# A change to a kernel

A Trainium2 kernel in Tile for eight cores. Each change is traced through the code before it is run; then its result is given, and at the end why.

## The inputs

From the reference program:

~~~python
kernel_name = 'mk_vit_tower_cls_d1_tok_img1024_r4_56a1a1'
~~~

The reference program's inputs, by name, type and shape, before any split over the cores:

~~~text
x: bfloat16 [8, 256, 64, 2]
cls_tok: bfloat16 [1, 1, 256]
L0_tok_log_dt: bfloat16 [256]
L0_tok_inv_A_real: bfloat16 [256, 64]
L0_tok_A_imag: bfloat16 [256, 64]
L0_tok_B_ri: bfloat16 [256, 64, 2]
L0_attn_in_proj_w: bfloat16 [1024, 256]
L0_attn_conv_w: bfloat16 [512, 1, 4]
L0_attn_conv_b: bfloat16 [512]
L0_attn_x_proj_w: bfloat16 [33, 512]
L0_attn_dt_proj_w: bfloat16 [512, 1]
L0_attn_dt_proj_b: bfloat16 [512]
L0_attn_A_log: bfloat16 [512, 16]
L0_attn_D: bfloat16 [512]
L0_attn_out_proj_w: bfloat16 [256, 512]
L0_attn_ln_gamma: bfloat16 [256]
L0_attn_ln_beta: bfloat16 [256]
L0_ffn_w_g: bfloat16 [256, 8]
L0_ffn_c_fc: bfloat16 [8, 256, 1024]
L0_ffn_c_proj: bfloat16 [8, 1024, 256]
~~~

## The kernel

This version passes the check below.

~~~python
from contextlib import ExitStack
import numpy as np
import ml_dtypes
import concourse.bass as bass
import concourse.tile as tile
from concourse import mybir
F32 = mybir.dt.float32
BF = mybir.dt.bfloat16
ALU = mybir.AluOpType
ACT = mybir.ActivationFunctionType
ALL = ("core_a", "core_b", "hbm")
GROUPS = [list(range(8))]
L = 257
CH = [(0, 65), (65, 129), (129, 193), (193, 257)]
NS = 16
PITCH = 66
CAP = 642.0
def input_shard_spec():
    return {
        "x": (None, ALL, None, None),
        "L0_tok_log_dt": (ALL,),
        "L0_tok_inv_A_real": (ALL, None),
        "L0_tok_A_imag": (ALL, None),
        "L0_tok_B_ri": (ALL, None, None),
    }
def _tables(nc):
    bf = ml_dtypes.bfloat16
    sele = np.zeros((16, 8), np.float32)
    for e in range(8):
        sele[e, e] = 1
        sele[8 + e, e] = 1
    rk = np.zeros((8, 16, 8), np.float32)
    for b in range(8):
        rk[b, :, :b] = 1
    s2 = np.zeros((16, 16), np.float32)
    for e in range(8):
        s2[e, 8 + e] = 1
    return dict(
        sele=nc.inline_tensor(sele.astype(bf), name="c_sele"),
        rk=nc.inline_tensor(rk.reshape(8, 128), name="c_rank"),
        s2=nc.inline_tensor(s2, name="c_s2"),
        iota8=nc.inline_tensor(np.broadcast_to(np.arange(8, dtype=np.float32), (128, 8)).copy(), name="c_iota8"),
    )
def kernel(tc: tile.TileContext, ins: dict, outs: list) -> None:
    with tc.manual_schedule(engines={mybir.EngineType.PE, mybir.EngineType.Activation, mybir.EngineType.DVE,
                                     mybir.EngineType.Pool, mybir.EngineType.SP}):
        _body(tc, ins, outs)
def _body(tc, ins, outs):
    nc = tc.nc
    out = outs[0]
    V, S, G, T, D = nc.vector, nc.scalar, nc.gpsimd, nc.tensor, nc.sync
    tb = _tables(nc)
    with ExitStack() as es:
        cst = es.enter_context(tc.sbuf_pool(name="cst", bufs=1))
        wrk = es.enter_context(tc.sbuf_pool(name="wrk", bufs=2))
        wp = es.enter_context(tc.sbuf_pool(name="wp", bufs=1, side="right"))
        ps2 = es.enter_context(tc.psum_pool(name="ps2", bufs=2))
        ps1 = es.enter_context(tc.psum_pool(name="ps1", bufs=1))
        fp_ = tc.sbuf_pool(name="fp", bufs=1, side="right")
        fpool = fp_.__enter__()
        kp = tc.sbuf_pool(name="kp", bufs=1)
        kpool = kp.__enter__()
        def bank(tag):
            pool = ps1 if tag in ("py", "pz") else ps2
            return pool.tile([128, 512], F32, name=tag, tag=tag)
        prm = kpool.tile([32, 257], BF, name="prm")
        xk = kpool.tile([128, 2, 128], BF, name="xk")
        S.preload_act_table_set("exp_and_others")
        D.dma_start(out=prm[:, 256:257], in_=ins["L0_tok_log_dt"][:].rearrange("(h o) -> h o", o=1))
        D.dma_start(out=prm[:, 0:64], in_=ins["L0_tok_inv_A_real"][:, :])
        S.dma_start(out=prm[:, 64:128], in_=ins["L0_tok_A_imag"][:, :])
        S.dma_start(out=xk[:], in_=ins["x"].rearrange("(j c) h n r -> (c h) j (n r)", j=2))
        D.dma_start(out=prm[:, 128:256], in_=ins["L0_tok_B_ri"][:, :, :].rearrange("h n r -> h (n r)"))
        def cw_(shape, dt, name):
            return kpool.tile(shape, dt, name=name)
        cw = cw_([128, 4, 4], BF, "cw")
        S.dma_start(out=cw[:], in_=ins["L0_attn_conv_w"][:, :, :].rearrange("(t p) o k -> p t (o k)", p=128))
        wi = cw_([128, 8, 256], BF, "wi")
        D.dma_start(out=wi[:], in_=ins["L0_attn_in_proj_w"][:, :].rearrange("(t p) d -> p t d", p=128))
        alog = cw_([128, 4, NS], BF, "alog")
        D.dma_start(out=alog[:], in_=ins["L0_attn_A_log"][:, :].rearrange("(t p) n -> p t n", p=128))
        xpw = cw_([33, 512], BF, "xpw")
        D.dma_start(out=xpw[:], in_=ins["L0_attn_x_proj_w"][:, :])
        rows = cw_([1, 3, 512], BF, "rows")
        D.dma_start(out=rows[:, 0, :], in_=ins["L0_attn_conv_b"][:].rearrange("(o d) -> o d", o=1))
        D.dma_start(out=rows[:, 1, :], in_=ins["L0_attn_dt_proj_w"][:, :].rearrange("d o -> o d"))
        D.dma_start(out=rows[:, 2, :], in_=ins["L0_attn_dt_proj_b"][:].rearrange("(o d) -> o d", o=1))
        clsr = cw_([1, 256], BF, "clsr")
        D.dma_start(out=clsr[:], in_=ins["cls_tok"][0])
        wo = cw_([128, 2, 512], BF, "wo")
        D.dma_start(out=wo[:], in_=ins["L0_attn_out_proj_w"][:, :].rearrange("(t p) d -> p t d", p=128))
        dsk = cw_([128, 4], BF, "dsk")
        D.dma_start(out=dsk[:], in_=ins["L0_attn_D"][:].rearrange("(t p) -> p t", p=128))
        gbb = cst.tile([128, 2, 256], BF, name="gbb")
        D.dma_start(out=gbb[:, 0, :], in_=ins["L0_attn_ln_gamma"][:].rearrange("(o d) -> o d", o=1).to_broadcast([128, 256]))
        D.dma_start(out=gbb[:, 1, :], in_=ins["L0_attn_ln_beta"][:].rearrange("(o d) -> o d", o=1).to_broadcast([128, 256]))
        wgb = cw_([128, 2, 8], BF, "wgb")
        D.dma_start(out=wgb[:], in_=ins["L0_ffn_w_g"][:, :].rearrange("(t p) e -> p t e", p=128))
        sele = cst.tile([16, 8], BF, name="sele")
        D.dma_start(out=sele[:], in_=tb["sele"][:])
        s2 = cst.tile([16, 16], F32, name="s2")
        D.dma_start(out=s2[:], in_=tb["s2"][:])
        iota8 = cst.tile([128, 8], F32, name="iota8")
        D.dma_start(out=iota8[:], in_=tb["iota8"][:])
        pid = nc.sync.partition_id()
        rkm = cst.tile([16, 8], F32, name="rkm")
        D.dma_start(out=rkm[:], in_=tb["rk"][bass.ds(pid, 1), :].rearrange("o (a b) -> (o a) b", b=8))
        fcw = [wp.tile([128, 2, 1024], BF, name=f"fcw{e}") for e in range(8)]
        pjw = [wp.tile([128, 8, 256], BF, name=f"pjw{e}") for e in range(8)]
        def load_expert(e):
            D.dma_start(out=fcw[e][:], in_=ins["L0_ffn_c_fc"][e].rearrange("(t p) f -> p t f", p=128))
            D.dma_start(out=pjw[e][:], in_=ins["L0_ffn_c_proj"][e].rearrange("(t p) f -> p t f", p=128))
        for e in range(2):
            load_expert(e)
        ones_f = kpool.tile([128, 128], F32, name="ones_f")
        G.memset(ones_f[:], 1.0)
        ident = cst.tile([128, 128], F32, name="ident")
        identb = cst.tile([128, 128], BF, name="identb")
        def diag(dst, src, n):
            G.affine_select(out=dst, in_=src.unsqueeze(2).to_broadcast([128, n, 128]),
                            pattern=[[0, n], [-1, 128]], compare_op=ALU.is_equal, fill=0.0,
                            base=0, channel_multiplier=1)
        diag(identb[:].unsqueeze(1), ones_f[:, 0:1], 1)
        diag(ident[:].unsqueeze(1), ones_f[:, 0:1], 1)
        eps = cst.tile([128, 1], F32, name="eps")
        G.memset(eps[:], 1e-5)
        onesr = cst.tile([1, L], BF, name="onesr")
        G.memset(onesr[:], 1.0)
        def newton(var, p, k, pool, tag, E=None):
            E = E or V
            t_ = pool.tile([128, 4], F32, name="nw" + tag, tag="nw" + tag)
            ve, y, a, hv = (t_[0:p, i:i + 1] for i in range(4))
            I32 = mybir.dt.int32
            V.tensor_scalar_add(ve, var, 1e-5)
            V.tensor_scalar(y.bitcast(I32), ve.bitcast(I32), 1, None, ALU.logical_shift_right)
            E.tensor_scalar(hv, ve, -0.5, None, ALU.mult)
            E.tensor_scalar(y.bitcast(I32), y.bitcast(I32), -1.0, float(0x5F3759DF), ALU.mult, ALU.add)
            for _ in range(2):
                E.tensor_scalar(a, hv, y, y, ALU.mult, ALU.mult)
                E.tensor_scalar(y, a, 1.5, y, ALU.add, ALU.mult)
            return y
        def kt(shape, name, dt=F32):
            return kpool.tile(shape, dt, name=name)
        cwh = kt([128, 16], "cwh")
        G.tensor_scalar_mul(cwh[:], cw[:].rearrange("p t k -> p (t k)"), 0.5)
        dconv = kt([128, 16, 128], "dconv", BF)
        for i in range(4):
            diag(dconv[:, 4 * i:4 * i + 4], cwh[:, 4 * i:4 * i + 4], 4)
        pq = bank("mm")
        pqv = pq[:, 0:80].rearrange("p (q h) -> p q h", q=5)
        srcs = [prm[:, 256:257].to_broadcast([32, 64]), prm[:, 0:64], prm[:, 64:128], prm[:, 128:256:2],
                prm[:, 129:256:2]]
        pq2 = bank("sc")
        pqw = pq2[:, 0:32].rearrange("p (q h) -> p q h", q=2)
        def params(qs, dst):
            for i, q in enumerate(qs):
                for hh in range(2):
                    o = slice(64 * hh, 64 * hh + 64)
                    T.matmul(dst[o, i, :], lhsT=srcs[q], rhs=identb[0:32, 16 * hh:16 * hh + 16], start=True, stop=True)
        params(range(3), pqv)
        et = kt([128, 2, 16], "et")
        S.activation(et[:], pqv[:, 0:2], ACT.Exp)
        params(range(3, 5), pqw)
        px = bank("mm")
        pxv = px[:, 0:256].rearrange("p (r h c) -> p r h c", r=2, h=16)
        idv = identb[:].rearrange("p (c q h) -> p q h c", c=4, q=2)
        for hh in range(2):
            o = slice(64 * hh, 64 * hh + 64)
            for j in range(2):
                for r in range(2):
                    T.matmul(pxv[o, r, :, 4 * j:4 * j + 4], lhsT=xk[:, j, r::2], rhs=idv[:, hh],
                             start=True, stop=True)
        z = kt([128, 2, 16], "z")
        V.scalar_tensor_tensor(z[:, 0], et[:, 1], -0.5, et[:, 0], ALU.mult, ALU.mult)
        V.scalar_tensor_tensor(z[:, 1], pqv[:, 2], 0.5, et[:, 0], ALU.mult, ALU.mult)
        zz = kt([128, 2, 16], "zz")
        V.tensor_mul(zz[:], z[:], z[:])
        sm = kt([128, 16], "sm")
        V.tensor_add(sm[:], zz[:, 0], zz[:, 1])
        den = kt([128, 16], "den")
        V.scalar_tensor_tensor(den[:], z[:, 0], -2.0, sm[:], ALU.mult, ALU.add)
        V.tensor_scalar_add(den[:], den[:], 1.0)
        rden = kt([128, 16], "rden")
        V.reciprocal(rden[:], den[:])
        V.tensor_scalar(sm[:], sm[:], -1.0, 1.0, ALU.mult, ALU.add)
        da = kt([128, 2, 16], "da")
        V.tensor_mul(da[:, 0], sm[:], rden[:])
        V.scalar_tensor_tensor(da[:, 1], z[:, 1], -2.0, rden[:], ALU.mult, ALU.mult)
        B2 = kt([128, 2, 16], "B2")
        S.mul(B2[:], pqw, 2.0)
        xs = kt([128, 2, 16, 8], "xs")
        S.copy(xs[:], pxv[:])
        halfI = kt([128, 128], "halfI", BF)
        S.mul(halfI[:], ident[:], 0.5)
        An = cst.tile([128, 4, NS], F32, name="An")
        S.activation(An[:], alog[:], ACT.Exp)
        dA_w = cst.tile([128, 4 * NS, 128], BF, name="dA_w")
        dD = cst.tile([128, 4, 128], BF, name="dD")
        def dA_diag(ts_):
            for t in ts_:
                diag(dA_w[:, t * NS:(t + 1) * NS], An[:, t], NS)
        hb = fpool.tile([1, 512], BF, name="hb")
        S.mul(hb[:], rows[:, 0, :], 0.5)
        dtb = fpool.tile([1, 512], BF, name="dtb")
        S.copy(dtb[:], rows[:, 2, :])
        wg = cst.tile([128, 2, 8], F32, name="wg")
        S.copy(wg[:], wgb[:])
        pk = [bank("sc"), bank("sc")]
        F32R = mybir.dt.float32r
        class Chain:
            def __init__(self, E, h0, nh, w):
                self.E, self.h0, self.nh = E, h0, nh
                self.Pl = kt([128, 2, nh, 33], "Pl" + w)
                self.Pr = kt([128, 2, nh, 64], "Pr" + w, F32R)
                self.t = kt([128, 2, 2, nh, 32], "t" + w)
                self.G01 = kt([128, 2, nh, 2, 8], "G01" + w)
                self.Gr = kt([128, 2, nh, 4, 8], "Gr" + w, F32R)
                self.t2 = kt([128, 2, 2, nh, 16], "t2" + w)
                self.hi = kt([128, 4, 2, nh], "hi" + w)
            def cmul(self, dst, src, m, n, conj=False, t=None):
                E, nh = self.E, self.nh
                t = self.t if t is None else t
                ta = t[:, 0, :, :, 0:n]
                tb_ = t[:, 1, :, :, 0:n]
                bc = lambda r: m[:, r].unsqueeze(2).unsqueeze(1).to_broadcast([128, 2, nh, n])
                E.tensor_tensor(ta, src, bc(0), ALU.mult)
                E.tensor_tensor(tb_, src, bc(1), ALU.mult)
                s0, s1 = (ALU.add, ALU.subtract) if conj else (ALU.subtract, ALU.add)
                E.tensor_tensor(dst(0), ta[:, 0], tb_[:, 1], s0)
                E.tensor_tensor(dst(1), ta[:, 1], tb_[:, 0], s1)
            def square(self, dst, src):
                E, nh = self.E, self.nh
                a, b = self.hi[:, 2], self.hi[:, 3]
                E.tensor_tensor(a, src, src[:, 0:1].to_broadcast([128, 2, nh]), ALU.mult)
                E.tensor_tensor(b[:, 0], src[:, 1], src[:, 1], ALU.mult)
                E.tensor_tensor(dst[:, 0], a[:, 0], b[:, 0], ALU.subtract)
                E.tensor_scalar_mul(dst[:, 1], a[:, 1], 2.0)
            def g0(self):
                hs_ = slice(self.h0, self.h0 + self.nh)
                self.cmul(lambda r: self.G01[:, r, :, 0, :], xs[:, :, hs_], B2[:, :, hs_], 8)
            def powers(self):
                E, P = self.E, self.Pl
                hs_ = slice(self.h0, self.h0 + self.nh)
                E.memset(P[:, 0, :, 0:1], 1.0)
                E.memset(P[:, 1, :, 0:1], 0.0)
                E.tensor_copy(P[:, :, :, 1], da[:, :, hs_])
                for k in range(5):
                    n = 1 << k
                    if k == 2:
                        self.g0()
                    self.cmul(lambda r: P[:, r, :, n + 1:2 * n + 1], P[:, :, :, 1:n + 1], P[:, :, :, n], n)
            def last(self):
                E, nh, P = self.E, self.nh, self.Pl
                t2 = self.t[:, :, :, :, 0:31]
                bc = lambda m, r, n: m[:, r].unsqueeze(2).unsqueeze(1).to_broadcast([128, 2, nh, n])
                E.tensor_tensor(t2[:, 0], P[:, :, :, 1:32], bc(P[:, :, :, 32], 0, 31), ALU.mult)
                self.square(self.hi[:, 0], P[:, :, :, 32])
                E.tensor_tensor(t2[:, 1], P[:, :, :, 1:32], bc(P[:, :, :, 32], 1, 31), ALU.mult)
                self.cmul(lambda r: self.G01[:, r, :, 1, :], self.G01[:, :, :, 0, :], self.hi[:, 0], 8, conj=True, t=self.t2)
                self.square(self.hi[:, 1], self.hi[:, 0])
                E.tensor_tensor(self.Pr[:, 0, :, 33:64], t2[:, 0, 0], t2[:, 1, 1], ALU.subtract)
                E.tensor_tensor(self.Pr[:, 1, :, 33:64], t2[:, 0, 1], t2[:, 1, 0], ALU.add)
                self.cmul(lambda r: self.Gr[:, r, :, 2:4, :].rearrange("p h a c -> p h (a c)"),
                          self.G01[:].rearrange("p r h a c -> p r h (a c)"), self.hi[:, 1], 16, conj=True, t=self.t2)
            def round_p(self):
                S.copy(self.Pr[:, :, :, 0:33], self.Pl[:])
            def round_g(self):
                S.copy(self.Gr[:, :, :, 0:2, :], self.G01[:])
            def mms(self, hh):
                for j in range(self.nh // 2):
                    hp = self.h0 // 2 + j
                    if True:
                        o = slice(64 * hh, 64 * hh + 64)
                        for r in range(2):
                            T.matmul(pk[hh][:, 64 * hp:64 * hp + 64],
                                     lhsT=self.Pr[o, r, 2 * j:2 * j + 2, :].rearrange("p h b -> p (h b)"),
                                     rhs=self.Gr[o, r, 2 * j:2 * j + 2].rearrange("p h a c -> p (h a c)"),
                                     start=(r == 0), stop=(r == 1))
        cg = Chain(G, 12, 4, "g")
        cv = Chain(V, 0, 12, "v")
        for ch in (cg, cv):
            ch.powers()
        wc = fpool.tile([128, 2, 4, 512], BF, name="wc")
        wz = fpool.tile([128, 2, 512], BF, name="wz")
        for et_ in range(4):
            for kk in range(2):
                p_ = bank("h1")
                T.matmul(p_[:], lhsT=wi[:, et_, 128 * kk:128 * kk + 128],
                         rhs=dconv[:, 4 * et_:4 * et_ + 4, :], start=True, stop=True)
                S.copy(wc[:, kk, :, 128 * et_:128 * et_ + 128], p_[:].rearrange("p (k e) -> p k e", k=4))
        for ch in (cg, cv):
            ch.round_p()
        warm = ps1.tile([128, 512], F32, name="warm", tag="pz")
        def keep_warm(k, rhs=None):
            for _ in range(k):
                if rhs is None:
                    T.matmul(warm[:], lhsT=identb[:], rhs=dconv[:, 0:4, :], start=True, stop=True)
                else:
                    T.matmul(warm[:, 0:256], lhsT=ident[:], rhs=rhs, start=True, stop=True)
        xpT = cst.tile([128, 4, 32], BF, name="xpT")
        p_ = bank("h1")
        for t in range(4):
            T.matmul(p_[:, 32 * t:32 * t + 32], lhsT=xpw[:, 128 * t:128 * t + 128],
                     rhs=identb[0:33, 1:33], start=True, stop=True)
        S.copy(xpT[:], p_[:, 0:128].rearrange("p (t m) -> p t m", t=4))
        cmp_ = fpool.tile([128, 4, 512], BF, name="cmp_")
        for t in range(4):
            p_ = bank("h1")
            T.matmul(p_[:], lhsT=xpw[0:1, 128 * t:128 * t + 128], rhs=rows[:, 1, :], start=True, stop=True)
            keep_warm(1)
            S.copy(cmp_[:, t, :], p_[:])
        for ch in (cg, cv):
            ch.last()
        for ch in (cg, cv):
            ch.round_g()
        keep_warm(4)
        tokq = cst.tile([65, 4, 2, 256], F32, name="tokq")
        xnb = fpool.tile([128, 2, L + 3], BF, name="xnb")
        G.memset(xnb[:, :, 0:3], 0.0)
        cst6 = kt([1, 6], "cst6")
        cmv = kt([1, 2], "cmv")
        V.bn_stats(cst6[:], clsr[:])
        V.bn_aggr(cmv[:], cst6[:])
        crs = newton(cmv[:, 1:2], 1, 1, kpool, "c")
        V.tensor_scalar(tokq[0:1, 0, 0], clsr[:], cmv[:, 0:1], crs, ALU.subtract, ALU.mult)
        G.tensor_tensor(tokq[0:1, 0, 1], clsr[:], gbb[0:1, 1, :], ALU.add)
        xclsb = kt([1, 256], "xclsb", BF)
        V.tensor_copy(xclsb[:], tokq[0:1, 0, 0])
        G.tensor_scalar_mul(An[:], An[:], -1.0)
        dA_diag(range(2))
        for hh in range(2):
            cv.mms(hh)
            cg.mms(hh)
        ks = kt([128, 32, 16], "ks")
        for hh in range(2):
            for q in range(2):
                o = slice(64 * q, 64 * q + 64)
                (V.tensor_copy if hh == 0 else S.copy)(
                    ks[o, :, 8 * hh:8 * hh + 8].rearrange("p ac h -> p h ac"),
                    pk[hh][o].rearrange("p (h q ac) -> p h q ac", h=8, q=2)[:, :, q])
        ptr = bank("mm")
        for a in range(4):
            T.transpose(ptr[:, 128 * a:128 * a + 128], ks[:, 8 * a:8 * a + 8].rearrange("p c h -> p (c h)"), ident[:])
        kts = kt([128, 2, 4, 64], "kts")
        for q in range(2):
            (V.tensor_copy if q == 0 else S.copy)(
                kts[:, q], ptr[:].rearrange("p (a q b) -> p q a b", a=4, q=2)[:, q])
        S.preload_act_table_set("natural_log_exp_and_others")
        p_ = bank("h1")
        for t in range(2):
            T.matmul(p_[:, t:t + 1], lhsT=xclsb[:, 128 * t:128 * t + 128], rhs=onesr[:, 0:1], start=True, stop=True)
        S.copy(xnb[:, :, 3], p_[:, 0:2])
        for kk in range(2):
            p_ = bank("h1")
            for et_ in range(4):
                T.matmul(p_[:, 128 * et_:128 * et_ + 128], lhsT=wi[:, 4 + et_, 128 * kk:128 * kk + 128],
                         rhs=halfI[:], start=True, stop=True)
            S.copy(wz[:, kk, :], p_[:])
        kall = fpool.tile([128, 2, 256], F32, name="kall")
        with tc.collective(replica_groups=GROUPS, shared_outs=[kall[:]], sems=1) as cc:
            (recv,) = cc.sems
            inc = cc.remote_dma_broadcast_einops(
                kall[:].rearrange("p q d -> p (q d)"), kts[:].rearrange("p q a b -> p (q a b)"),
                remote_sem=recv, rearrange="R (S h) f -> S (R h) f", sizes={"S": 8})
            cc.wait_inc(recv, inc, acquire=[kall[:]])
        dA_diag(range(2, 4))
        diag(dD[:], dsk[:], 4)
        keep_warm(2, kall[:, 0])
        tok = fpool.tile([128, 2, 2, 256], F32, name="tok")
        st6 = fpool.tile([128, 2, 6], F32, name="st6")
        mv = fpool.tile([128, 2, 2], F32, name="mv")
        for q in range(2):
            V.bn_stats(st6[:, q], kall[:, q])
            V.bn_aggr(mv[:, q], st6[:, q])
        rs = fpool.tile([128, 2], F32, name="rs")
        S.activation(rs[:], mv[:, :, 1], ACT.Ln, bias=eps[:])
        S.activation(rs[:], rs[:], ACT.Exp, scale=-0.5)
        S.preload_act_table_set("exp_and_others")
        for q in range(2):
            V.tensor_scalar(tok[:, q, 0], kall[:, q], mv[:, q, 0:1], rs[:, q:q + 1], ALU.subtract, ALU.mult)
        pxn = bank("mm")
        for q in range(2):
            for t in range(2):
                T.transpose(pxn[:, 256 * q + 128 * t:256 * q + 128 * t + 128],
                            tok[:, q, 0, 128 * t:128 * t + 128], ident[:])
        pxv_ = pxn[:].rearrange("p (q t k) -> p t k q", q=2, t=2)
        S.copy(xnb[:, :, 4:68].rearrange("p t (k q) -> p t k q", q=2), pxv_[:, :, 0:32])
        V.tensor_copy(xnb[:, :, 68:260].rearrange("p t (k q) -> p t k q", q=2), pxv_[:, :, 32:128])
        G.tensor_tensor(tok[:, :, 1], kall[:], gbb[:, 1:2, :].to_broadcast([128, 2, 256]), ALU.add)
        for c in range(4):
            for q in range(2):
                r0 = 1 if c == 0 else 0
                D.dma_start(out=tokq[r0 + q:r0 + q + 63:2, c], in_=tok[32 * c:32 * c + 32, q])
        kp.__exit__(None, None, None)
        sp_ = tc.sbuf_pool(name="sp", bufs=1, reuse_waits="tile")
        spool = sp_.__enter__()
        xc = cst.tile([128, 4, L], BF, name="xc")
        gz = cst.tile([128, 4, L], BF, name="gz")
        dt = cst.tile([128, 4, L], BF, name="dt")
        u = cst.tile([128, 4, L], BF, name="u")
        xd = cst.tile([32, L], BF, name="xd")
        def group_banks(n, tags=("h1", "h1")):
            k = 512 // n
            if k >= 4:
                b = bank("h1")
                return [(b[:, n * i:n * i + n]) for i in range(4)], [(0, 4, b[:, 0:4 * n].rearrange("p (t l) -> p t l", t=4))]
            b = [bank(t_) for t_ in tags]
            return ([b[i // 2][:, n * (i % 2):n * (i % 2) + n] for i in range(4)],
                    [(2 * j, 2 * j + 2, b[j][:, 0:2 * n].rearrange("p (t l) -> p t l", t=2)) for j in range(2)])
        def front_xc(l0, l1, tanh=True):
            n = l1 - l0
            blk, grp = group_banks(n, ("pz", "h1"))
            def mms(i):
                es_ = slice(128 * i, 128 * i + 128)
                T.matmul(blk[i], lhsT=hb[:, es_], rhs=onesr[:, 0:n], start=True, stop=False)
                for k in range(4):
                    for kk in range(2):
                        T.matmul(blk[i], lhsT=wc[:, kk, k, es_], rhs=xnb[:, kk, k + l0:k + l1],
                                 start=False, stop=(k == 3 and kk == 1))
            ths = {}
            def act(j):
                a, b, g = grp[j]
                th = fpool.tile([128, b - a, n], F32, name="th", tag="th", bufs=2)
                if tanh:
                    S.activation(th[:], g, ACT.Tanh)
                else:
                    sigm(th, g)
                ths[j] = th
            def fin(j):
                a, b, g = grp[j]
                if tanh:
                    V.scalar_tensor_tensor(xc[:, a:b, l0:l1], ths[j][:], 1.0, g, ALU.add, ALU.mult)
                else:
                    V.scalar_tensor_tensor(xc[:, a:b, l0:l1], ths[j][:], 2.0, g, ALU.mult, ALU.mult)
            return mms, act, fin
        def front_dt(l0, l1):
            n = l1 - l0
            def xd_():
                p_ = bank("mm")
                for t in range(4):
                    T.matmul(p_[0:32, 0:n], lhsT=xpT[:, t], rhs=xc[:, t, l0:l1], start=(t == 0), stop=(t == 3))
                (S.copy if l0 else V.tensor_copy)(xd[:, l0:l1], p_[0:32, 0:n])
            xd_()
            blk, grp = group_banks(n)
            for i in range(4):
                ts_ = slice(128 * i, 128 * i + 128)
                T.matmul(blk[i], lhsT=dtb[:, ts_], rhs=onesr[:, 0:n], start=True, stop=False)
                for k in range(4):
                    T.matmul(blk[i], lhsT=cmp_[:, k, ts_], rhs=xc[:, k, l0:l1], start=False, stop=(k == 3))
            fin = []
            for (a, b, g) in grp:
                ab = fpool.tile([128, b - a, n], F32, name="ab", tag="th", bufs=2)
                S.activation(ab[:], g, ACT.Abs)
                S.activation(ab[:], ab[:], ACT.Exp, scale=-1.0)
                S.activation(ab[:], ab[:], ACT.Ln, bias=1.0)
                fin.append((a, b, g, ab))
            def done():
                for (a, b, g, ab) in fin:
                    V.scalar_tensor_tensor(dt[:, a:b, l0:l1], g, 0.0, ab[:], ALU.max, ALU.add)
                for (a, b, g, ab) in fin:
                    V.tensor_tensor(u[:, a:b, l0:l1], dt[:, a:b, l0:l1], xc[:, a:b, l0:l1], ALU.mult)
            return done
        def sigm(th, g):
            S.activation(th[:], g, ACT.Exp, scale=-2.0)
            S.activation(th[:], th[:], ACT.Ln, bias=1.0)
            S.activation(th[:], th[:], ACT.Exp, scale=-1.0)
        def front_z(l0, l1):
            n = l1 - l0
            blk, grp = group_banks(n)
            for i in range(4):
                for kk in range(2):
                    T.matmul(blk[i], lhsT=wz[:, kk, 128 * i:128 * i + 128], rhs=xnb[:, kk, 3 + l0:3 + l1],
                             start=(kk == 0), stop=(kk == 1))
            fin = []
            for (a, b, g) in grp:
                th = fpool.tile([128, b - a, n], F32, name="thz", tag="thz", bufs=2)
                sigm(th, g)
                fin.append((gz[:, a:b, l0:l1], th[:], g))
            def done():
                for (o_, th, g) in fin:
                    V.scalar_tensor_tensor(o_, th, 2.0, g, ALU.mult, ALU.mult)
            return done
        NB, NDB = 6, 4
        dAs = [spool.tile([128, NS, PITCH], F32, name=f"dAs{i}") for i in range(NB)]
        dBs = [spool.tile([128, NS, PITCH], BF, name=f"dBs{i}") for i in range(NDB)]
        hs = [spool.tile([128, NS, PITCH], BF, name=f"hs{i}") for i in range(5)]
        bcs = [spool.tile([128, 2, NS, PITCH], BF, name=f"bcs{i}") for i in range(2)]
        pys = {}
        scr = tc.dram_tile([3, 32, 64], BF, name="scr")
        def bc_store():
            D.dma_start(out=scr.rearrange("c r l -> r c l"), in_=xd[:, 65:257].rearrange("r (c l) -> r c l", c=3))
        def bc_load(c):
            for g in range(2):
                D.dma_start(out=bcs[c % 2][:, g, :, 2:66],
                            in_=scr[c - 1:c, 16 * g:16 * g + 16].to_broadcast([128, NS, 64]))
        def prep_bc0(g, ev):
            l0, l1 = CH[0]
            bc = bcs[0]
            for a in range(2):
                p_ = bank("sc")
                for k in range(8):
                    r_ = 16 * g + 8 * a + k
                    T.matmul(p_[:, 64 * k:64 * k + 64], lhsT=identb[0:32, r_:r_ + 1].to_broadcast([32, 128]),
                             rhs=xd[:, 1:65], start=True, stop=True)
                ev(bc[:, g, 8 * a:8 * a + 8, 2:66], p_[:].rearrange("p (n l) -> p n l", l=64))
            if g == 0:
                p_ = bank("mm")
                T.matmul(p_[:, 0:32], lhsT=xd[:, 0:1].to_broadcast([32, 128]), rhs=identb[0:32, 0:32],
                         start=True, stop=True)
                V.tensor_copy(bc[:, :, :, 1], p_[:, 0:32].rearrange("p (g n) -> p g n", g=2))
        def prep_dA(c, t):
            l0, l1 = CH[c]
            dA = dAs[(4 * c + t) % NB]
            for a in range(2):
                p_ = bank("sc")
                for k in range(8):
                    T.matmul(p_[:, 64 * k:64 * k + 64], lhsT=dA_w[:, t * NS + 8 * a + k, :],
                             rhs=dt[:, t, l1 - 64:l1], start=True, stop=True)
                S.activation(dA[:, 8 * a:8 * a + 8, 2:66], p_[:].rearrange("p (n l) -> p n l", l=64), ACT.Exp)
        def prep_dB(c, t, E=G):
            l0, l1 = CH[c]
            q0 = l1 - 64
            dB, bc = dBs[(4 * c + t) % NDB], bcs[c % 2]
            E.tensor_tensor(dB[:, :, 2:66], u[:, t, q0:l1].unsqueeze(1).to_broadcast([128, NS, 64]),
                            bc[:, 0, :, 2:66], ALU.mult)
            if c == 0:
                E.tensor_tensor(dB[:, :, 1:2], u[:, t, 0:1].unsqueeze(1).to_broadcast([128, NS, 1]),
                                bc[:, 0, :, 1:2], ALU.mult)
        def carry(c, t):
            if c:
                s_ = 4 * c + t
                G.tensor_copy(dBs[s_ % NDB][:, :, 1:2], hs[(s_ - 4) % 5][:, :, 65:66])
        chs = {}
        def scan(c, t):
            s_ = 4 * c + t
            flat = lambda x: x[:].rearrange("p a b -> p (a b)")
            h, bc = hs[s_ % 5], bcs[c % 2]
            V.tensor_tensor_scan(flat(h), flat(dAs[s_ % NB]), flat(dBs[s_ % NDB]), 0.0, ALU.mult, ALU.add)
        def cmulh(c, t):
            s_ = 4 * c + t
            h, bc = hs[s_ % 5], bcs[c % 2]
            chh = wrk.tile([128, NS, 66], BF, name="chh")
            V.tensor_tensor(chh[:, :, 2:66], h[:, :, 2:66], bc[:, 1, :, 2:66], ALU.mult)
            if c == 0:
                V.tensor_tensor(chh[:, :, 1:2], h[:, :, 1:2], bc[:, 1, :, 1:2], ALU.mult)
            chs[s_] = chh
        def reduce_n(c, t):
            l0, l1 = CH[c]
            n = l1 - l0
            if t == 0:
                pys[c] = bank("py")
            o_ = pys[c][:, n * t:n * t + n]
            chh = chs.pop(4 * c + t)
            T.matmul(o_, lhsT=dD[:, t, :], rhs=xc[:, t, l0:l1], start=True, stop=False)
            for k in range(NS):
                T.matmul(o_, lhsT=identb[:], rhs=chh[:, k, (1 if c == 0 else 2):66], start=False, stop=(k == NS - 1))
        st = {}
        def tail1(c):
            l0, l1 = CH[c]
            n = l1 - l0
            yg = wrk.tile([128, 4, n], BF, name="yg", tag="yg")
            V.tensor_tensor(yg[:], pys[c][:, 0:4 * n].rearrange("p (t l) -> p t l", t=4), gz[:, :, l0:l1], ALU.mult)
            po = bank("mm")
            T.matmul(po[0:n, 0:256], lhsT=ident[0:n, 0:n], rhs=tokq[0:n, c, 0], start=True, stop=False)
            for t in range(4):
                T.matmul(po[0:n, 0:256], lhsT=yg[:, t], rhs=woT[:, t, :], start=False, stop=(t == 3))
            st[c] = po
        def tail2a(c, E):
            l0, l1 = CH[c]
            n = l1 - l0
            po = st[c]
            s6 = wrk.tile([65, 6], F32, name="s6", tag="s6")
            m2 = wrk.tile([65, 2], F32, name="m2", tag="m2")
            V.bn_stats(s6[0:n], po[0:n, 0:256])
            V.bn_aggr(m2[0:n], s6[0:n])
            st[c] = (po, m2, newton(m2[0:n, 1:2], n, 1, wrk, "t", E))
        def tail2b(c, E):
            l0, l1 = CH[c]
            n = l1 - l0
            po, m2, rs = st[c]
            tm = wrk.tile([65, 256], F32, name="tm", tag="tm")
            V.scalar_tensor_tensor(tm[0:n], po[0:n, 0:256], m2[0:n, 0:1], gbb[0:n, 0, :], ALU.subtract, ALU.mult)
            V.scalar_tensor_tensor(h2t[0:n, c], tm[0:n], rs, tokq[0:n, c, 1], ALU.mult, ALU.add)
            s6 = wrk.tile([65, 6], F32, name="s6", tag="s6")
            m2 = wrk.tile([65, 2], F32, name="m2", tag="m2")
            V.bn_stats(s6[0:n], h2t[0:n, c])
            V.bn_aggr(m2[0:n], s6[0:n])
            st[c] = (m2, newton(m2[0:n, 1:2], n, 1, wrk, "t", E))
        def tail2c(c):
            l0, l1 = CH[c]
            n = l1 - l0
            m2, rs = st[c]
            x3 = wrk.tile([65, 256], F32, name="x3", tag="x3")
            V.tensor_scalar(x3[0:n], h2t[0:n, c], m2[0:n, 0:1], rs, ALU.subtract, ALU.mult)
            p_ = bank("mm")
            for t in range(2):
                T.transpose(p_[:, n * t:n * t + n], x3[0:n, 128 * t:128 * t + 128], ident[0:n, 0:n])
            st[c] = p_
        def tail3(c, ev):
            l0, l1 = CH[c]
            n = l1 - l0
            pv = st.pop(c)[:, 0:2 * n].rearrange("p (t l) -> p t l", t=2)
            x3T = wrk.tile([128, 2, n], F32, name="x3T", tag="x3T")
            ev(x3T[:], pv)
            S.copy(xt[:, :, l0:l1], pv)
            st[c] = x3T
        def tail3l(c):
            l0, l1 = CH[c]
            n = l1 - l0
            x3T = st.pop(c)
            pl = bank("mm")
            for t in range(2):
                T.matmul(pl[0:n, 0:8], lhsT=x3T[:, t], rhs=wg[:, t], start=(t == 0), stop=(t == 1))
            st[c] = pl
        def tail3b(c, E):
            l0, l1 = CH[c]
            n = l1 - l0
            pl = st.pop(c)
            m8 = wrk.tile([65, 8], F32, name="m8")
            i8 = wrk.tile([65, 8], mybir.dt.uint32, name="i8")
            V.max_with_indices(m8[0:n], i8[0:n], pl[0:n, 0:8])
            dl = wrk.tile([65, 1], F32, name="dl")
            E.tensor_tensor(dl[0:n], m8[0:n, 1:2], m8[0:n, 0:1], ALU.subtract)
            i8f = wrk.tile([65, 2], F32, name="i8f")
            E.tensor_copy(i8f[0:n], i8[0:n, 0:2])
            st[c] = (dl, i8f)
        def tail4(c, E):
            l0, l1 = CH[c]
            n = l1 - l0
            dl, i8f = st.pop(c)
            thr_ = wrk.tile([65, 1], F32, name="thr_")
            S.activation(thr_[0:n], dl[0:n], ACT.Tanh, scale=0.5)
            pp = wrk.tile([65, 2], F32, name="pp")
            E.tensor_scalar(pp[0:n, 0:1], thr_[0:n], -0.5, 0.5, ALU.mult, ALU.add)
            E.tensor_scalar(pp[0:n, 1:2], thr_[0:n], 0.5, 0.5, ALU.mult, ALU.add)
            mwt = wrk.tile([65, 2, 16], F32, name="mwt")
            for k in range(2):
                E.tensor_scalar(mwt[0:n, 0, 8 * k:8 * k + 8], iota8[0:n], i8f[0:n, k:k + 1], None, ALU.is_equal)
                E.tensor_scalar(mwt[0:n, 1, 8 * k:8 * k + 8], iota8[0:n], i8f[0:n, k:k + 1], pp[0:n, k:k + 1],
                                ALU.is_equal, ALU.mult)
            st[c] = mwt
        def tail5(c, ev):
            l0, l1 = CH[c]
            n = l1 - l0
            mwt = st.pop(c)
            pm = bank("mm")
            for k in range(2):
                T.transpose(pm[0:16, 66 * k:66 * k + n], mwt[0:n, k, :], ident[0:n, 0:n])
            ev(mw[:, :, l0:l1], pm[0:16, 0:132].rearrange("p (k l) -> p k l", k=2)[:, :, 0:n])
        def expert(c, e):
            l0, l1 = CH[c]
            n = l1 - l0
            g_ = wrk.tile([128, 8, n], BF, name="g_", tag="g_", bufs=3)
            fs = 8 if n * 8 <= 512 else 4
            for f0 in range(0, 8, fs):
                p_ = bank("h1")
                for f in range(fs):
                    for t in range(2):
                        T.matmul(p_[:, n * f:n * f + n], lhsT=fcw[e][:, t, 128 * (f0 + f):128 * (f0 + f) + 128],
                                 rhs=xt[:, t, l0:l1], start=(t == 0), stop=(t == 1))
                S.activation(g_[:, f0:f0 + fs], p_[:, 0:fs * n].rearrange("p (f l) -> p f l", l=n), ACT.Gelu)
            gs[(c, e)] = g_
        gs, pzs = {}, {}
        def proj(c, e, store=True):
            l0, l1 = CH[c]
            n = l1 - l0
            g_ = gs.pop((c, e))
            if e % 2 == 0:
                pzs[c] = bank("pz")
            pz = pzs[c]
            for m in range(2):
                w = 2 * (e % 2) + m
                for f in range(8):
                    T.matmul(pz[:, n * w:n * w + n], lhsT=pjw[e][:, f, 128 * m:128 * m + 128], rhs=g_[:, f],
                             start=(f == 0), stop=(f == 7))
            if e % 2 == 1 and not store:
                return pz
            if e % 2 == 1:
                S.copy(Y[:, e - 1:e + 1, :, c, 0:n].rearrange("p e m l -> p (e m) l"),
                       pz[:, 0:4 * n].rearrange("p (w l) -> p w l", w=4))
        def moe(c, seq):
            for w in seq.split():
                (expert if w[0] == "f" else proj)(c, int(w[1]))
        mms0, act0, fin0 = front_xc(0, 65)
        for i in range(4):
            mms0(i)
        act0(0)
        fin0(0)
        S.preload_act_table_set("natural_log_exp_and_others")
        woT = cst.tile([128, 4, 256], BF, name="woT")
        for j in range(2):
            p_ = bank("h1")
            for t in range(2):
                for m in range(2):
                    T.matmul(p_[:, 256 * t + 128 * m:256 * t + 128 * m + 128],
                             lhsT=wo[:, m, 128 * (2 * j + t):128 * (2 * j + t) + 128], rhs=identb[:],
                             start=True, stop=True)
            S.copy(woT[:, 2 * j:2 * j + 2, :], p_[:].rearrange("p (t m) -> p t m", t=2))
        for t_ in dAs:
            G.memset(t_[:, :, 0:2], 0.0)
        for t_ in dBs:
            G.memset(t_[:, :, 0:2], 0.0)
        dt0 = front_dt(0, 65)
        prep_bc0(0, V.tensor_copy)
        mms1, act1, fin1 = front_xc(65, 257, tanh=False)
        mms1(0)
        dt0()
        prep_dA(0, 0)
        prep_dB(0, 0, V)
        prep_bc0(1, S.copy)
        prep_dA(0, 1)
        prep_dB(0, 1)
        mms1(1)
        act1(0)
        prep_dA(0, 2)
        prep_dB(0, 2)
        mms1(2)
        mms1(3)
        act1(1)
        scan(0, 0)
        cmulh(0, 0)
        prep_dA(0, 3)
        prep_dB(0, 3)
        reduce_n(0, 0)
        scan(0, 1)
        cmulh(0, 1)
        reduce_n(0, 1)
        scan(0, 2)
        fin1(0)
        fin1(1)
        cmulh(0, 2)
        dt1 = front_dt(65, 257)
        bc_store()
        bc_load(1)
        z0 = front_z(0, 65)
        reduce_n(0, 2)
        scan(0, 3)
        cmulh(0, 3)
        dt1()
        prep_dA(1, 0)
        carry(1, 0)
        prep_dB(1, 0, V)
        z0()
        reduce_n(0, 3)
        for e in range(2, 5):
            load_expert(e)
        bc_load(2)
        for e in range(5, 8):
            load_expert(e)
        for t in range(1, 3):
            prep_dA(1, t)
            carry(1, t)
            prep_dB(1, t)
            if t == 1:
                z1 = front_z(65, 257)
        for c in range(1, 4):
            p = c - 1
            q = c - 2
            scan(c, 0)
            tail1(p)
            cmulh(c, 0)
            if c == 1:
                prep_dA(1, 3)
                carry(1, 3)
                prep_dB(1, 3)
            if c == 3:
                moe(0, "p6 p7")
            if q >= 0:
                tail3l(q)
                moe(q, "f0 f1 p0 f2 p1")
            reduce_n(c, 0)
            scan(c, 1)
            tail2a(p, G)
            cmulh(c, 1)
            if q >= 0:
                moe(q, "f3 p2 f4 p3")
                tail3b(q, V)
            reduce_n(c, 1)
            if q >= 0:
                moe(q, "f5 p4")
            if c == 1:
                z1()
                fp_.__exit__(None, None, None)
                tp = es.enter_context(tc.sbuf_pool(name="tp", bufs=1, side="right", reuse_waits="tile"))
                h2t = tp.tile([65, 4, 256], F32, name="h2t")
                xt = tp.tile([128, 2, L], BF, name="xt")
                mw = tp.tile([16, 2, L], F32, name="mw")
                Y = tp.tile([128, 8, 2, 4, 66], BF, name="Y")
            scan(c, 2)
            tail2b(p, G)
            cmulh(c, 2)
            if c < 3:
                prep_dA(c + 1, 0)
                carry(c + 1, 0)
                prep_dB(c + 1, 0)
                prep_dA(c + 1, 1)
                if q >= 0:
                    moe(q, "p5")
                reduce_n(c, 2)
                carry(c + 1, 1)
                prep_dB(c + 1, 1)
                prep_dA(c + 1, 2)
                prep_dA(c + 1, 3)
            else:
                moe(q, "f6 p5")
                reduce_n(c, 2)
                tail4(0, G)
                moe(q, "f7")
                tail5(0, S.copy)
            scan(c, 3)
            tail2c(p)
            cmulh(c, 3)
            tail3(p, S.copy)
            if c < 3:
                reduce_n(c, 3)
                if q >= 0:
                    moe(q, "f6 f7")
                for t in range(2, 4):
                    carry(c + 1, t)
                    prep_dB(c + 1, t)
                if c == 1:
                    bc_load(3)
            else:
                moe(q, "p6")
                reduce_n(c, 3)
        tail1(3)
        moe(1, "p7")
        moe(2, "f0")
        tail3l(2)
        tail4(1, G)
        moe(2, "f1 p0")
        tail2a(3, V)
        tail3b(2, V)
        moe(2, "f2 p1")
        tail4(2, G)
        tail2b(3, V)
        moe(2, "f3 p2 f4 p3")
        tail5(1, S.copy)
        moe(2, "f5 p4")
        tail2c(3)
        tail5(2, S.copy)
        tail3(3, V.tensor_copy)
        moe(2, "f6 p5")
        tail3l(3)
        tail3b(3, V)
        tail4(3, V)
        moe(2, "f7 p6")
        moe(3, "f0")
        tail5(3, V.tensor_copy)
        moe(2, "p7")
        moe(3, "f1 p0")
        sp_.__exit__(None, None, None)
        ep = es.enter_context(tc.sbuf_pool(name="ep", bufs=1, reuse_waits="tile"))
        zer = ep.tile([16, L], F32, name="zer")
        G.memset(zer[:], 0.0)
        cum = ep.tile([16, L], F32, name="cum")
        V.tensor_tensor_scan(cum[:], mw[:, 0, :], zer[:], 0.0, ALU.add, ALU.add)
        cnt = cst.tile([16, 1], F32, name="cnt")
        V.tensor_copy(cnt[:], cum[:, L - 1:L])
        call = cst.tile([16, 8, 1], F32, name="call")
        with tc.collective(replica_groups=GROUPS, shared_outs=[call[:]], sems=1) as cc:
            (recv,) = cc.sems
            inc = cc.remote_dma_broadcast_einops(call[:], cnt[:], remote_sem=recv, repeat="R p f -> S p R f")
            cc.wait_inc(recv, inc, acquire=[call[:]])
        moe(3, "f2 p1")
        cm = cst.tile([16, 8], F32, name="cm")
        V.tensor_tensor(cm[:], call[:].rearrange("p r o -> p (r o)"), rkm[:], ALU.mult)
        po = bank("mm")
        T.matmul(po[0:16, 0:8], lhsT=ident[0:16, 0:16], rhs=cm[:], start=True, stop=False)
        T.matmul(po[0:16, 0:8], lhsT=s2[:], rhs=call[:].rearrange("p r o -> p (r o)"), start=False, stop=True)
        off = cst.tile([16, 1], F32, name="off")
        V.tensor_reduce(off[:], po[0:16, 0:8], mybir.AxisListType.X, ALU.add)
        thr = cst.tile([16, 1], F32, name="thr")
        V.tensor_scalar(thr[:], off[:], -1.0, CAP, ALU.mult, ALU.add)
        wk = cst.tile([16, L], BF, name="wk")
        V.scalar_tensor_tensor(wk[:], cum[:], thr[:], mw[:, 1, :], ALU.is_le, ALU.mult)
        def weights(c):
            l0, l1 = CH[c]
            n = l1 - l0
            wbc = ep.tile([128, 8, 66], BF, name="wbc", tag="wbc", bufs=4)
            for a in range(2):
                pw = bank("sc")
                for e in range(4):
                    T.matmul(pw[:, n * e:n * e + n], lhsT=sele[:, 4 * a + e:4 * a + e + 1].to_broadcast([16, 128]),
                             rhs=wk[:, l0:l1], start=True, stop=True)
                (V.tensor_copy if a == 0 else S.copy)(wbc[:, 4 * a:4 * a + 4, 0:n], pw[:, 0:4 * n].rearrange("p (e l) -> p e l", l=n))
            return wbc
        pfs = {}
        def accum(c, yw, e0, ne):
            l0, l1 = CH[c]
            n = l1 - l0
            if e0 == 0:
                pfs[c] = bank("mm")
            for m in range(2):
                for e in range(ne):
                    T.matmul(pfs[c][0:n, 128 * m:128 * m + 128], lhsT=yw[:, e, m, :], rhs=identb[:],
                             start=(e0 + e == 0 and m == 0), stop=(e0 + e == 7), skip_group_check=True)
        def combine(c, wbc, e0=0, ne=8):
            l0, l1 = CH[c]
            n = l1 - l0
            yw = ep.tile([128, ne, 2, n], BF, name="yw", tag="yw", bufs=3)
            for m in range(2):
                V.tensor_tensor(yw[:, :, m, :], Y[:, e0:e0 + ne, m, c, 0:n], wbc[:, e0:e0 + ne, 0:n], ALU.mult)
            if ne == 8:
                V.tensor_tensor(yw[:, 0:4], yw[:, 0:4], yw[:, 4:8], ALU.add)
                V.tensor_tensor(yw[:, 0:2], yw[:, 0:2], yw[:, 2:4], ALU.add)
            return yw
        def acc(c, yw, e0=0, ne=8):
            l0, l1 = CH[c]
            n = l1 - l0
            if ne == 8:
                pfs[c] = bank("mm")
                for m in range(2):
                    for e in range(2):
                        T.matmul(pfs[c][0:n, 128 * m:128 * m + 128], lhsT=yw[:, e, m, :], rhs=identb[:],
                                 start=(e == 0), stop=(e == 1))
            else:
                accum(c, yw, e0, ne)
        def proj_w(c, e, wbc):
            l0, l1 = CH[c]
            n = l1 - l0
            pz = proj(c, e, store=False)
            yw = ep.tile([128, 2, 2, n], BF, name="yw2", tag="yw2", bufs=2)
            V.tensor_tensor(yw[:], pz[:, 0:4 * n].rearrange("p (e m l) -> p e m l", e=2, m=2),
                            wbc[:, e - 1:e + 1, 0:n].unsqueeze(2).to_broadcast([128, 2, 2, n]), ALU.mult)
            return yw
        def send(c):
            l0, l1 = CH[c]
            n = l1 - l0
            fo = ep.tile([n, 256], BF, name=f"fo{c}")
            V.tensor_tensor(fo[:], pfs[c][0:n, 0:256], h2t[0:n, c], ALU.add)
            fa = ep.tile([n, 8, 256], BF, name=f"fa{c}")
            with tc.collective(replica_groups=GROUPS, shared_outs=[fa[:]], sems=1) as cc:
                (recv,) = cc.sems
                inc = cc.remote_dma_broadcast_einops(fa[:], fo[:], remote_sem=recv, repeat="R p f -> S p R f")
                cc.wait_inc(recv, inc, acquire=[fa[:]])
            D.dma_start(out=out[:, l0:l1, :].rearrange("b t d -> t b d"), in_=fa[:])
        moe(3, "f3 p2")
        ws = [weights(0), weights(1)]
        moe(3, "f4 p3")
        ws += [weights(2), weights(3)]
        y0 = combine(0, ws[0])
        moe(3, "f5 p4")
        acc(0, y0)
        send(0)
        y1 = combine(1, ws[1])
        expert(3, 6)
        y3 = combine(3, ws[3], 0, 4)
        y45 = proj_w(3, 5, ws[3])
        acc(1, y1)
        send(1)
        acc(3, y3, 0, 4)
        y2 = combine(2, ws[2])
        expert(3, 7)
        accum(3, y45, 4, 2)
        proj(3, 6)
        acc(2, y2)
        send(2)
        y67 = proj_w(3, 7, ws[3])
        accum(3, y67, 6, 2)
        send(3)
~~~

## The check

Each version is built for the chip and then run in the instruction-level simulator with its race detector on. The run must end, and the outputs must be finite and agree with the reference within bounds. A version can fail by a data race, a semaphore race, a deadlock, NaN or inf, wrong values, a read of memory that it has not written, or a refusal by the build. The simulator fills memory that was never written with NaN and refuses most reads of bytes that still belong to an earlier tile. Tile gives a tile its slot at its first write; tiles of one tag take their slots in the order in which the code first writes them, while other ready work may be reordered; a deadlock over slots is found when the kernel is built. The race detector takes semaphore waits and drains, with what follows from them, as order. Queue order serves between TensorE's matmuls and transposes, except in the row-tile case below; on another engine it does not order a compute instruction's write after an earlier compute instruction's read, whatever the distance. It also counts as data races, when nothing orders them, two engines on one PSUM bank and 32-partition quadrant, reads included; two matmuls from different row tiles of one tiling mode into one bank and quadrant; and two Pool instructions in which different Q7 cores both read or both write the same 16 partitions, the cores being counted from each operand's start partition. A wait on an engine's compute instruction covers its earlier compute instructions. Most reads of SBUF or PSUM bytes last written under another tensor's name are refused, padding included.

## Change 1, to the kernel above

~~~diff
--- before.py
+++ after.py
@@ -204,7 +204,6 @@
         dtb = fpool.tile([1, 512], BF, name="dtb")
         S.copy(dtb[:], rows[:, 2, :])
         wg = cst.tile([128, 2, 8], F32, name="wg")
-        S.copy(wg[:], wgb[:])
         pk = [bank("sc"), bank("sc")]
         F32R = mybir.dt.float32r
         class Chain:
@@ -307,13 +306,11 @@
         for t in range(4):
             p_ = bank("h1")
             T.matmul(p_[:], lhsT=xpw[0:1, 128 * t:128 * t + 128], rhs=rows[:, 1, :], start=True, stop=True)
-            keep_warm(1)
             S.copy(cmp_[:, t, :], p_[:])
         for ch in (cg, cv):
             ch.last()
         for ch in (cg, cv):
             ch.round_g()
-        keep_warm(4)
         tokq = cst.tile([65, 4, 2, 256], F32, name="tokq")
         xnb = fpool.tile([128, 2, L + 3], BF, name="xnb")
         G.memset(xnb[:, :, 0:3], 0.0)
@@ -350,6 +347,7 @@
         for t in range(2):
             T.matmul(p_[:, t:t + 1], lhsT=xclsb[:, 128 * t:128 * t + 128], rhs=onesr[:, 0:1], start=True, stop=True)
         S.copy(xnb[:, :, 3], p_[:, 0:2])
+        S.copy(wg[:], wgb[:])
         for kk in range(2):
             p_ = bank("h1")
             for et_ in range(4):
@@ -725,6 +723,8 @@
         scan(0, 1)
         cmulh(0, 1)
         reduce_n(0, 1)
+        warm = bank("sc")
+        keep_warm(4)
         scan(0, 2)
         fin1(0)
         fin1(1)
@@ -806,7 +806,6 @@
                 reduce_n(c, 2)
                 tail4(0, G)
                 moe(q, "f7")
-                tail5(0, S.copy)
             scan(c, 3)
             tail2c(p)
             cmulh(c, 3)
@@ -821,11 +820,12 @@
                 if c == 1:
                     bc_load(3)
             else:
+                reduce_n(c, 3)
                 moe(q, "p6")
-                reduce_n(c, 3)
         tail1(3)
         moe(1, "p7")
         moe(2, "f0")
+        tail5(0, S.copy)
         tail3l(2)
         tail4(1, G)
         moe(2, "f1 p0")
@@ -840,8 +840,8 @@
         tail2c(3)
         tail5(2, S.copy)
         tail3(3, V.tensor_copy)
+        tail3l(3)
         moe(2, "f6 p5")
-        tail3l(3)
         tail3b(3, V)
         tail4(3, V)
         moe(2, "f7 p6")
~~~

### Trace

1. The hunks in diff order.
 - `S.copy(wg[:], wgb[:])` moves from the setup to just after `S.copy(xnb[:, :, 3], ...)`. Buffers: `wg` (cst) and `wgb` (kpool).
 - `keep_warm(1)` (four trips) and `keep_warm(4)` go. Buffers: `warm`, tag pz, and reads of `identb` and `dconv`.
 - After `reduce_n(0, 1)`: `warm = bank("sc")` and `keep_warm(4)`. Buffers: tag sc, `identb`, and `dconv` in kpool.
 - `tail5(0, S.copy)` moves from c=3 to after `tail1(3)`, p7 and f0. It uses tag mm and writes `mw`.
 - `reduce_n(3, 3)` and `p6` swap (tags py and pz).
 - `tail3l(3)` goes ahead of `f6 p5` (tag mm).

2. `wg`: does anything read it before the new write? Its only reader is `tail3l`, far later. `wgb` is still read before `kp.__exit__`. Both are SBUF operands of ScalarE, so the move closes.

3. Removed warming: do its matmuls carry anything? They write only `warm`, which nobody reads. `keep_warm(2, kall[:, 0])` is now the first write of the pz tile and uses `start=True`, so no stale data matters.

4. The new `keep_warm(4)` runs with `rhs` None, so it executes `T.matmul(warm[:], lhsT=identb[:], rhs=dconv[:, 0:4, :], ...)`. The nested function sees the rebound `warm`, a 512-column fp32 bank, which is legal. Both sc slots were last used by `prep_dA(0,3)`, and its Exp frees them.

5. Whose bytes does `dconv` hold by then? It is `kt([128, 16, 128], "dconv", BF)`, 4096 bytes a partition in kpool. Ahead of it come about 514+512+32+4096+128+1024+3072+512+2048 bytes plus small tiles, so it lies near 12.6 to 16.8 KB. After `kp.__exit__`, `sp` opens on the same side. Each `dAs` tile is 16·66·4 = 4224 bytes: dAs2 spans 8448 to 12672 and dAs3 spans 12672 to 16896. `G.memset(t_[:, :, 0:2], 0.0)` writes all six before `front_dt(0, 65)`, and `prep_dA(0, 3)` fills dAs3 before the new matmuls. The new read therefore comes after the space has been handed on.

6. Is a late kpool read harmless in itself? `wo` is also read after the exit, but ahead of the memsets in code, so a memset can wait for it. For `dconv` the reader is behind. If the slot's release counts every accessor, the Pool memset of dAs3 waits for the new PE matmuls. Those stand behind `reduce_n(0, 1)`, which needs `scan(0, 1)`, which needs the dBs memsets that Pool queues after dAs3. That is a cycle. If the release did not count the late reader, the matmuls would read bytes last written under dAs3's name. Either way the read fails.

7. `tail5(0)`: does the mm tag (two slots) still turn over? The new order of first writes is `tail2c(2)`'s p_ in X, `tail1(3)`'s po in Y, `tail5(0)`'s pm in X once `tail3(2)` has read it, then `tail3l(2)`'s pl. With slots taken in turn, pl needs Y. po's last reader is `tail2b(3)`, and VectorE has `tail3b(2)`, which reads pl, ahead of it. PE would wait for VectorE and VectorE for PE, a second cycle. If any free slot may be taken, pl gets X after `tail5`'s copy and this place closes. In the old order pm came before p_, so pl fell on p_'s slot. `mw` is first needed whole by the `cum` scan, still later.

8. `reduce_n(3, 3)` before `p6`: py and pz are separate single-slot tags. `pz` for expert 6 of chunk 1 follows the copy of p5, and `chs` key 15 was set by `cmulh(3, 3)`. Queue order on PE settles the rest.

9. `tail3l(3)` earlier: `tail3(3, V.tensor_copy)` has already put x3T in `st[3]`, and pl takes the mm slot after `tail5(2)`'s pm, which an S.copy frees. `tail3b(3)` follows as before. Nothing opens here.

10. Weighing: step 5 is certain by address. The new matmuls want a kpool tile whose space earlier code must already hold. Since a tile's release hangs on all its accessors, the likeliest first sign is a cycle over slots found at the build, with step 7 a second possible cycle of the same kind. A refused read of another tile's bytes is the alternative if the release ignores the late reader. The forecast is a deadlock.

Verdict before the run: it deadlocks (chance of passing: 3 in 100).

### Result

The version deadlocked.

~~~text
concourse.bass_interp.DeadlockException: Deadlock detected!
Core 0, ins I-536, BassTilePoolBoundary (release boundary of pool kp) from kernel.py::392 deadlocked waiting for instruction I-883, InstMatmult from kernel.py::296 to complete in instruction I-536
Core 0, ins I-536, BassTilePoolBoundary (release boundary of pool kp) from kernel.py::392 deadlocked waiting for instruction I-884, InstMatmult from kernel.py::296 to complete in instruction I-536
Core 0, ins I-536, BassTilePoolBoundary (release boundary of pool kp) from kernel.py::392 deadlocked waiting for instruction I-3196, BassTileRelease from test.py::541 to start in instruction I-536
Core 0, ins I-537, BassTilePoolBoundary (alloc boundary of pool sp) from kernel.py::394 deadlocked waiting for instruction I-536, BassTilePoolBoundary (release boundary of pool kp) from kernel.py::392 to start in instruction I-537
Core 0, ins I-619, InstMemset from kernel.py::698 deadlocked waiting for instruction I-537, BassTilePoolBoundary (alloc boundary of pool sp) from kernel.py::394 to complete in instruction I-619
Core 0, ins I-620, InstMemset from kernel.py::698 deadlocked waiting for instruction I-537, BassTilePoolBoundary (alloc boundary of pool sp) from kernel.py::394 to complete in instruction I-620
Core 0, ins I-620, InstMemset from kernels/tile_own_fb0013aad7
~~~

## Trying a fix

Steps 5 and 6: `I-536`, the release of `kp`, waits for `I-883` and `I-884` reading `dconv`; `I-537` and memsets `I-619`, `I-620` wait behind it. The warming needs a live operand: `dA_w` in `cst` fits. Step 7's possible cycle is closed by `tail5(0, S.copy)` before `tail1(3)`.

~~~diff
--- before.py
+++ after.py
@@ -294,5 +294,5 @@
             for _ in range(k):
                 if rhs is None:
-                    T.matmul(warm[:], lhsT=identb[:], rhs=dconv[:, 0:4, :], start=True, stop=True)
+                    T.matmul(warm[:], lhsT=identb[:], rhs=dA_w[:, 0:4, :], start=True, stop=True)
                 else:
                     T.matmul(warm[:, 0:256], lhsT=ident[:], rhs=rhs, start=True, stop=True)
@@ -823,8 +823,8 @@
                 reduce_n(c, 3)
                 moe(q, "p6")
+        tail5(0, S.copy)
         tail1(3)
         moe(1, "p7")
         moe(2, "f0")
-        tail5(0, S.copy)
         tail3l(2)
         tail4(1, G)
~~~

`dA_w[:, 0:4, :]` has the same 512 bf16 columns, is written before `prep_dA(0, 0)` and stays in `cst`, so `kp` no longer waits for late matmuls. No space is added. In tag mm the order becomes `p_`, `pm`, `po`, `pl`; whether slots go in turn or by freedom, `pl` need not wait for `tail2b(3)`. A fault hidden elsewhere in the reordered tail is the remaining risk, and it looks small. Chance of passing: 88 in 100.

The patched version passed the check.

The run confirms that the patched version gets past the build and passes; it was not run on a chip. The first edit cures the fault: the four warming matmuls stay and read a tile that outlives them. The release of `kp` still waits for late matmuls, those of `woT` that read `wo`, but no longer for the warming ones. The second edit gives up part of the delay of `tail5(0, S.copy)`, which again stands ahead of `moe(1, "p7")`. It was not tested alone, so its need is not proven. The code shows no other place to mend.

## Why change 1 failed

A pool's release boundary waits for the reads of its tiles that the code places after the exit; the message prints that wait. Before the change no such read depended on an sp tile: the `woT` matmuls read `wo` after `kp.__exit__(None, None, None)`, but need nothing from sp, so their wait ends. The calls of `keep_warm` without `rhs` all stood before the exit.

On a chip. The build stops while the instructions are being ordered, so no program exists and nothing reaches a chip.

The trace in hindsight. The forecast was right. Step 6 decided it: the late `dconv` reader, the release that counts it, and the path through `reduce_n(0, 1)` back to the memsets. The result settles that step's doubt about whether a release counts a late reader. The address sums of step 5 decide less: both printed memsets wait for the sp boundary, so the hold is not on `dAs3` alone. Whether all sp tiles wait is not printed. Step 7's second cycle was conditional on slots taken strictly in turn. The printed lines of the message do not show it, and the patched version changes the order of the mm tiles there.

To carry over. When a read or a write of a pool's tile is added after that pool's `__exit__`, check whether that instruction depends, through its queue, its data or the slot of another tile it uses, on tiles of the pool that takes over the space.
